# A change to a kernel

A Trainium2 kernel in raw Bass. Each change is traced through the code before it is run; then its result is given, and at the end why.

## The inputs

From the reference program:

~~~python
kernel_name = 'mk_xattn_ffn_d1_seqx_r4_555d32'
~~~

The reference program's inputs, by name, type and shape:

~~~text
x: float32 [4, 512, 512]
ctx_512: float32 [4, 512, 128]
L0_xattn_Wq: float32 [128, 128]
L0_xattn_Wk: float32 [128, 128]
L0_xattn_gamma_raw: float32 []
L0_ffn_gate_w: float32 [8, 512]
L0_ffn_w1: float32 [8, 352, 512]
L0_ffn_w2: float32 [8, 512, 352]
L0_ffn_w3: float32 [8, 352, 512]
L0_ffn_sw1: float32 [352, 512]
L0_ffn_sw2: float32 [512, 352]
L0_ffn_sw3: float32 [352, 512]
L0_ffn_expert_bias: float32 [8]
~~~

## The kernel

This version passes the check below. Parts that the changes do not touch are left out, as marked.

~~~python
from contextlib import ExitStack
import concourse.bass as bass
from concourse import mybir
ALU = mybir.AluOpType
ACT = mybir.ActivationFunctionType
AX = mybir.AxisListType
F32 = mybir.dt.float32
BF16 = mybir.dt.bfloat16
U32 = mybir.dt.uint32
I32 = mybir.dt.int32
P = 128
NB = 4
N = 512
D = 512
DC = 128
TOK = NB * N
TB = N // P
NT = NB * TB
DK = D // P
E = 8
HID = 352
HC = [(c, min(P, HID - c)) for c in range(0, HID, P)]
NH = len(HC)
TOPK_ATT = int(N * 0.3)
ROUNDS = (TOPK_ATT - 1) // 8
SIM_SCALE = 1.0 / (32.0 ** 0.5 * 4.0)
EPS = 1e-5
NEG = -3.0e38
GUESS = (0.35, 0.52, 0.70)
COUNTS = 3
AIM = float(TOPK_ATT - 4)
LEAST, MOST = float(TOPK_ATT - 8), float(TOPK_ATT - 1)
SLOTS = 2
REGION = TOK + P
U = 4
NR = -(-(TOK * SLOTS // P + E - 1) // U) * U
IDLE = NR - TOK * SLOTS // P
ROWS = E * REGION + IDLE * P
def xattn_moe_kernel(nc, x, ctxT, wqT, wkT, gamma, gate_wT, w1T, w3T, w2T, sw1T, sw3T, sw2T, bias, out):
    xs_dram = nc.dram_tensor("xs_sorted", (ROWS, D), BF16, kind="Internal").ap()
    ro_dram = nc.dram_tensor("routed_out", (NR * P, D), BF16, kind="Internal").ap()
    with ExitStack() as ctx:
        def sb(name, shape, dt=F32):
            return ctx.enter_context(nc.sbuf_tensor(name, shape, dt))
        def sem(name):
            return ctx.enter_context(nc.semaphore(name))
        bank = [ctx.enter_context(nc.psum_tensor(f"bank{i}", [P, 512], F32)) for i in range(8)]
# ... lines 48 to 53 left out
        ew1 = sb("ew1", [P, E, DK * HID], BF16)
        ew3 = sb("ew3", [P, E, DK * HID], BF16)
        ew2 = sb("ew2", [P, E, NH * D], BF16)
        xr = sb("xr", [P, NT, D])
# ... lines 58 to 60 left out
        S = sb("S", [P, 2, TB, N])
        A = sb("A", [P, TB, N])
        y = sb("y", [P, TB, D])
        yT = sb("yT", [P, 2, DK, N])
        work = sb("work", [P, 2, N])
        junk = sb("junk", [P, TB, N], BF16)
        junka = sb("junka", [P, N], BF16)
        sil = sb("sil", [P, 2, N])
        hsh = sb("hsh", [P, NH, N])
        xs = sb("xs", [P, 2, SLOTS, D], BF16)
        zrow = sb("zrow", [P, D], BF16)
        ident = sb("ident", [P, P])
        identb = sb("identb", [P, P], BF16)
        before = sb("before", [P, P], BF16)
# ... lines 75 to 77 left out
        ebase = sb("ebase", [P, E])
# ... lines 79 to 102 left out
        over = sb("over", [P, 2, TB], U32)
# ... lines 104 to 115 left out
        sc = sb("sc", [P, TB, E])
        scb = sb("scb", [P, TB, E])
        top = sb("top", [P, TB, 8])
        topi = sb("topi", [P, TB, 8], U32)
        topf = sb("topf", [P, TB, SLOTS])
        oh = sb("oh", [P, SLOTS, NT, E])
        shift = sb("shift", [P, E])
        outf = sb("outf", [P, SLOTS, NT])
        outu = sb("outu", [P, SLOTS, NT], U32)
        tmp8 = sb("tmp8", [P, SLOTS, TB, E])
        gate = sb("gate", [P, SLOTS, TB])
        Mb = sb("Mb", [P, TB, E], BF16)
        pos = sb("pos", [P, TB, E])
        posf = sb("posf", [P, SLOTS, NT])
        posu = sb("posu", [P, NT, SLOTS], U32)
        carry = sb("carry", [P, E])
        padf = sb("padf", [P, E])
# ... lines 133 to 135 left out
        ntl = sb("ntl", [P, E])
        cumm = sb("cumm", [P, E, E])
        cum = sb("cum", [P, E])
# ... lines 139 to 141 left out
        cprev = sb("cprev", [1, NR])
        ete = sb("ete", [1, NR])
        rowf = sb("rowf", [1, NR])
        etab = sb("etab", [1, NR], I32)
        rowtab = sb("rowtab", [1, NR], I32)
        def bf(v, shape_from, **kw):
            return v.bitcast(BF16).rearrange(shape_from, **kw)
        xin = bf(S[:, 0, 0:2, :].rearrange("p a n -> p (a n)"), "p (u d) -> p u d", u=U)
        osb = bf(S[:, 0, 2:4, :].rearrange("p a n -> p (a n)"), "p (u d) -> p u d", u=U)
        gb = bf(S[:, 1, 0:2, :].rearrange("p a n -> p (a n)"), "p (u k d) -> p u k d", u=2, k=SLOTS)
        xT = bf(S[:, 1, 2, :], "p (u c t) -> p u c t", u=2, c=DK)
        rsil = A[:, 0:2, 0:HID]
        rh = bf(A[:, 2, 0:NH * P], "p (u h) -> p u h", u=2)
# ... lines 155 to 162 left out
        consts = sem("consts")
# ... lines 164 to 193 left out
        sel_done = sem("sel_done")
        rank_mm = sem("rank_mm")
        pos_done = sem("pos_done")
        xs_done = sem("xs_done")
        scat = [sem(f"scat{i}") for i in range(2 * SLOTS)]
        zero_set = sem("zero_set")
        idle_zeroed = sem("idle_zeroed")
        pad_idx = sem("pad_idx")
        pad_out = sem("pad_out")
        tables = sem("tables")
        out_rows = sem("out_rows")
        g_mm = sem("g_mm")
        u_mm = sem("u_mm")
        sil_done = sem("sil_done")
        hsh_done = sem("hsh_done")
        so_mm = sem("so_mm")
        so_add = sem("so_add")
        xin_in = [sem(f"xin_in{i}") for i in range(U)]
        rx_mm = sem("rx_mm")
        rx_sb = sem("rx_sb")
        rg_mm = sem("rg_mm")
# ... lines 215 to 219 left out
        ro_mm = sem("ro_mm")
        ro_sb = sem("ro_sb")
        ro_out = [sem(f"ro_out{i}") for i in range(U)]
        got = [sem(f"got{i}") for i in range(2)]
        comb = sem("comb")
        stored = sem("stored")
        dve_step = sem("dve_step")
        block = ctx.enter_context(nc.Block())
        x_v = x.rearrange("(t p) d -> p t d", p=P)
        out_v = out.rearrange("(t p) d -> p t d", p=P)
        @block.sync
        def _(sp):
            sp.dma_start(wq[:, :], wqT).then_inc(qkw_in, 16)
            sp.dma_start(wk[:, :], wkT).then_inc(qkw_in, 16)
            sp.dma_start(hT[:, 0, :], ctxT[:, 0:N]).then_inc(ctx_in[0], 16)
            sp.dma_start(xr[:, 0:TB, :], x_v[:, 0:TB, :]).then_inc(x_in[0], 16)
            sp.dma_start(gam[:, 0:1], gamma.to_broadcast([P, 1])).then_inc(small_in, 16)
            sp.dma_start(biasb[:, :], bias.to_broadcast([P, E])).then_inc(small_in, 16)
            sp.dma_start(gw[:, :, :], gate_wT).then_inc(small_in, 16)
            sp.dma_start(hT[:, 1, :], ctxT[:, N:2 * N]).then_inc(ctx_in[1], 16)
            sp.dma_start(xr[:, TB:2 * TB, :], x_v[:, TB:2 * TB, :]).then_inc(x_in[1], 16)
            sp.dma_start(sw1[:, :, :], sw1T).then_inc(shared_in, 16)
            sp.dma_start(sw3[:, :, :], sw3T).then_inc(shared_in, 16)
            for c, (h0, hn) in enumerate(HC):
                sp.dma_start(sw2[0:hn, c, :], sw2T[h0:h0 + hn, :]).then_inc(shared_in, 16)
            for b in range(2, NB):
                sp.wait_ge(qk_mm, 2 * (b - 1))
                sp.dma_start(hT[:, b % 2, :], ctxT[:, b * N:(b + 1) * N]).then_inc(ctx_in[b], 16)
                sp.dma_start(xr[:, b * TB:(b + 1) * TB, :], x_v[:, b * TB:(b + 1) * TB, :]).then_inc(x_in[b], 16)
            sp.wait_ge(tables, 1)
            for s in scat:
                sp.wait_ge(s, 16 * NT // 2)
            sp.wait_ge(pad_out, 16 * E)
            sp.wait_ge(idle_zeroed, 16)
            def load(t, u):
                row = sp.value_load(rowtab[0:1, bass.ds(t, 1)], min_val=0, max_val=ROWS - P)
                sp.dma_start(xin[:, u, :], xs_dram[bass.ds(row, P), :]).then_inc(xin_in[u], 16)
            for u in range(U):
                load(u, u)
            with sp.Fori(1, NR // U) as it:
                for u in range(U):
                    sp.wait_ge(rx_mm, it * U + (u + 1 - U))
                    load(it * U + u, u)
            for g in range(NT):
                sp.wait_ge(comb, g + 1)
                sp.dma_start(out_v[:, g, :], xr[:, g, :]).then_inc(stored, 16)
            sp.wait_ge(stored, 16 * NT)
        @block.gpsimd
        def _(pool):
            g_ = nc.gpsimd
            g_.memset(ident[:, :], 0.0).then_inc(const_base, 1)
            g_.memset(before[:, :], 1.0).then_inc(const_base, 1)
            g_.memset(tri8[:, :, :], 1.0).then_inc(const_base, 1)
            g_.memset(zrow[:, :], 0.0).then_inc(zero_set, 1)
            g_.memset(onesb[:, :], 1.0).then_inc(consts, 1)
            g_.memset(mhalf[:, :], -0.5).then_inc(consts, 1)
            g_.memset(half[:, :], 0.5).then_inc(consts, 1)
            g_.memset(onef[:, :], 1.0).then_inc(consts, 1)
            g_.iota(iota8[:, :], [[1, E]], base=0, channel_multiplier=0,
                    allow_small_or_imprecise_dtypes=True).then_inc(consts, 1)
            g_.iota(iotap[:, :], [[0, 1]], base=0, channel_multiplier=1,
                    allow_small_or_imprecise_dtypes=True).then_inc(consts, 1)
            g_.iota(ebase[:, :], [[REGION, E]], base=0, channel_multiplier=0,
                    allow_small_or_imprecise_dtypes=True).then_inc(consts, 1)
            g_.iota(k128[:, :], [[P, TOK // P]], base=0, channel_multiplier=0,
                    allow_small_or_imprecise_dtypes=True).then_inc(consts, 1)
# ... lines 286 to 288 left out
            g_.affine_select(out=ident[:, :], in_=ident[:, :], compare_op=ALU.not_equal, fill=1.0,
                             base=0, pattern=[[-1, P]], channel_multiplier=1).then_inc(consts, 1)
            g_.affine_select(out=before[:, :], in_=before[:, :], compare_op=ALU.is_gt, fill=0.0,
                             base=0, pattern=[[1, P]], channel_multiplier=-1).then_inc(consts, 1)
            g_.affine_select(out=tri8[:, :, :], in_=tri8[:, :, :], compare_op=ALU.is_ge, fill=0.0,
                             base=0, pattern=[[1, E], [-1, E]], channel_multiplier=0).then_inc(consts, 1)
            pool.wait_ge(zero_set, 1)
            pool.dma_start(xs_dram[E * REGION:ROWS, :].rearrange("(t p) d -> p t d", p=P),
                           zrow[:, :].rearrange("p (t d) -> p t d", t=1).to_broadcast([P, IDLE, D])
                           ).then_inc(idle_zeroed, 16)
            def deviation(b):
                pool.wait_ge(var_s, b + 1)
                g_.tensor_tensor(sds[:, :], mvs[:, :, 1], half[:, :], ALU.pow).then_inc(std_s, 1)
            def inverse1(b):
                pool.wait_ge(var1, b + 1)
                g_.tensor_tensor(rs[:, :], ve[:, :], mhalf[:, :], ALU.pow).then_inc(rstd1, 1)
            def inverse2(b):
                pool.wait_ge(var2, b + 1)
                g_.tensor_tensor(rs2[:, :], ve2[:, :], mhalf[:, :], ALU.pow).then_inc(rstd2, 1)
# ... lines 308 to 314 left out
            for b in range(NB):
# ... lines 316 to 318 left out
                if b + 1 < NB:
                    deviation(b + 1)
                    inverse1(b + 1)
                pool.wait_ge(pos_done, b + 1)
                for i in range(TB):
                    g = b * TB + i
                    for k in range(SLOTS):
                        pool.wait_ge(xs_done, g * SLOTS + k + 1)
                        g_.indirect_dma_start(
                            xs_dram, bass.IndirectOffsetOnAxis(posu[:, g, k:k + 1], 0),
                            xs[:, g % 2, k, :], None).then_inc(scat[g % 2 * SLOTS + k], 16)
            pool.wait_ge(pad_idx, 1)
            for e in range(E):
                g_.indirect_dma_start(xs_dram, bass.IndirectOffsetOnAxis(padu[:, e:e + 1], 0),
                                      zrow[:, :], None).then_inc(pad_out, 16)
            pool.wait_ge(tables, 1)
            with pool.Fori(0, NR // U) as it:
                for u in range(U):
                    pool.wait_ge(ro_sb, it * U + (u + 1))
                    pool.dma_start(ro_dram[bass.ds((it * U + u) * P, P), :], osb[:, u, :]).then_inc(ro_out[u], 16)
            for s in ro_out:
                pool.wait_ge(s, 16 * (NR // U))
            pool.wait_ge(out_rows, 1)
            for g in range(NT):
                if g >= 2:
                    pool.wait_ge(comb, g - 1)
                for k in range(SLOTS):
                    g_.indirect_dma_start(gb[:, g % 2, k, :], None, ro_dram,
                                          bass.IndirectOffsetOnAxis(outu[:, k, g:g + 1], 0)).then_inc(got[g % 2], 16)
        @block.scalar
        def _(act):
            def qk_copy(b):
                for j, (dst, n) in enumerate(((qT, 0), (kT, 1))):
                    act.wait_ge(qk_mm, 2 * b + j + 1)
                    nc.scalar.copy(dst[:, :], bank[n][:, :]).then_inc(qk_sb, 1)
# ... lines 354 to 401 left out
            def scaled(b):
                act.wait_ge(gates, b + 1)
                for i in range(TB):
                    g = b * TB + i
                    for k in range(SLOTS):
                        if g >= 2:
                            act.wait_ge(scat[g % 2 * SLOTS + k], 16 * (g // 2))
                        nc.scalar.activation(xs[:, g % 2, k, :], y[:, i, :], ACT.Copy,
                                             scale=gate[:, k, i:i + 1]).then_inc(xs_done, 1)
            def silu_shared(b, c):
                n, hn = b * NH + c, HC[c][1]
                act.wait_ge(g_mm, n + 1)
                if n >= 2:
                    act.wait_ge(hsh_done, n - 1)
                nc.scalar.activation(sil[0:hn, n % 2, :], bank[4][0:hn, :], ACT.Silu).then_inc(sil_done, 1)
# ... lines 417 to 446 left out
            def silu_routed(t, u):
                act.wait_ge(rg_mm, t + 1)
                nc.scalar.activation(rsil[:, u % 2, :], bank[u % 2][:, 0:HID], ACT.Silu).then_inc(rs_done, 1)
            def out_routed(t, u):
                act.wait_ge(ro_mm, t + 1)
                nc.scalar.copy(osb[:, u % U, :], bank[6][:, :]).then_inc(ro_sb, 1)
            def step(it, u, first=False, second=False):
                t, v = it * U + u, (u - 1) % U
                if not first or u >= 2:
                    act.wait_ge(rh_done, t - 1)
                silu_routed(t, u)
                if first and u == 0:
                    return
                if u == 0 and not second:
                    act.wait_ge(ro_out[v], it * 16 - 16)
                elif u >= 1 and not first:
                    act.wait_ge(ro_out[v], it * 16)
                out_routed(t - 1, v)
# ... lines 465 to 474 left out
        def _(pe):
            def project(b):
                if b == 0:
                    pe.wait_ge(qkw_in, 32)
                pe.wait_ge(ctx_in[b], 16)
                for j, w in enumerate((wq, wk)):
                    if b >= 1:
                        pe.wait_ge(sim_sb, (b - 1) * TB + 3 + j)
                    nc.tensor.matmul(bank[j][:, :], w[:, :], hT[:, b % 2, :], start=True, stop=True).then_inc(qk_mm, 1)
            def similarity(b):
                pe.wait_ge(qk_sb, 2 * b + 2)
                for i in range(TB):
                    if i >= 2:
                        pe.wait_ge(sim_sb, b * TB + i - 1)
                    nc.tensor.matmul(bank[i % 2][:, :], qT[:, i * P:(i + 1) * P], kT[:, :],
                                     start=True, stop=True).then_inc(sim_mm, 1)
# ... lines 491 to 532 left out
            def shared_g(b, c):
                h0, hn = HC[c]
                n = b * NH + c
                if n == 0:
                    pe.wait_ge(shared_in, 16 * (2 + NH))
                if n >= 1:
                    pe.wait_ge(sil_done, n)
                if c == 0 and b >= 1:
                    pe.wait_ge(so_add, b * TB)
                for k in range(DK):
                    mm = nc.tensor.matmul(bank[4][0:hn, :], sw1[:, k, h0:h0 + hn], yT[:, b % 2, k, :],
                                          start=(k == 0), stop=(k == DK - 1))
                mm.then_inc(g_mm, 1)
            def shared_u(b, c):
                h0, hn = HC[c]
                n = b * NH + c
                if n >= 1:
                    pe.wait_ge(hsh_done, n)
                for k in range(DK):
                    mm = nc.tensor.matmul(bank[5][0:hn, :], sw3[:, k, h0:h0 + hn], yT[:, b % 2, k, :],
                                          start=(k == 0), stop=(k == DK - 1))
                mm.then_inc(u_mm, 1)
            def shared_out(b):
                pe.wait_ge(hsh_done, (b + 1) * NH)
                for i in range(TB):
                    if i >= 2:
                        pe.wait_ge(so_add, b * TB + i - 1)
                    for c, (h0, hn) in enumerate(HC):
                        mm = nc.tensor.matmul(bank[6 - 2 * (i % 2)][:, :], hsh[0:hn, c, i * P:(i + 1) * P],
                                              sw2[0:hn, c, :], start=(c == 0), stop=(c == NH - 1))
                    mm.then_inc(so_mm, 1)
            def flag_sum(b):
                pe.wait_ge(found_done, b + 1)
                nc.tensor.matmul(bank[7][0:1, 2 * TB * E + E:2 * TB * E + E + 1], found[:, :], onef[:, :],
                                 start=True, stop=True).then_inc(flag_mm, 1)
            project(0)
            pe.wait_ge(const_dve, 1)
            pe.wait_ge(consts, 12)
            similarity(0)
            project(1)
            similarity(1)
# ... lines 574 to 595 left out
                shared_g(NB - 1, c)
                shared_u(NB - 1, c)
            shared_out(NB - 1)
            def turn_x(t, u, turn):
                pe.wait_ge(xin_in[u], turn * 16 + 16)
                for c in range(DK):
                    mm = nc.tensor.transpose(bank[2 + u % 2][:, :].bitcast(BF16)[:, c * P:(c + 1) * P],
                                             xin[:, u, c * P:(c + 1) * P], identb[:, :])
                mm.then_inc(rx_mm, 1)
            def up(e, w, dst, u):
                for k in range(DK):
                    mm = nc.tensor.matmul(dst[:, 0:HID], xT[:, u % 2, k, :], w[:, e, k * HID:(k + 1) * HID],
                                          start=(k == 0), stop=(k == DK - 1))
                return mm
            def turn_h(u):
                for c in range(NH):
                    mm = nc.tensor.transpose(bank[7][:, :].bitcast(BF16)[:, c * P:(c + 1) * P],
                                             rh[:, u % 2, c * P:(c + 1) * P], identb[:, :])
                mm.then_inc(rt_mm, 1)
            def down(e):
                for c, (h0, hn) in enumerate(HC):
                    mm = nc.tensor.matmul(bank[6][:, :], rhT[0:hn, c, :], ew2[0:hn, e, c * D:(c + 1) * D],
                                          start=(c == 0), stop=(c == NH - 1))
                mm.then_inc(ro_mm, 1)
            def expert(t):
                return pe.value_load(etab[0:1, bass.ds(t, 1)], min_val=0, max_val=E - 1)
            def step(it, u, e1, e, first=False, last=False):
                t = it * U + u
                if not last:
                    if not first or u >= 1:
                        pe.wait_ge(rx_sb, t)
                    turn_x(t + 1, (u + 1) % U, it + (u + 1) // U)
                pe.wait_ge(rx_sb, t + 1)
                if not first or u >= 2:
                    pe.wait_ge(rs_done, t - 1)
                up(e, ew1, bank[u % 2], u).then_inc(rg_mm, 1)
                e2 = expert(t + 1) if u + 1 < U else None
                if not first or u >= 1:
                    pe.wait_ge(rh_done, t)
                    if not first or u >= 2:
                        pe.wait_ge(rt_sb, t - 1)
                    turn_h(u - 1)
                up(e, ew3, bank[4 + u % 2], u).then_inc(ru_mm, 1)
                if not first or u >= 1:
                    pe.wait_ge(rt_sb, t)
                    if not first or u >= 2:
                        pe.wait_ge(ro_sb, t - 1)
                    down(e1)
                return e2
            def turn(it, first=False, last=False):
                e1, e = None if first else expert(it * U - 1), expert(it * U)
                for u in range(U):
                    e1, e = e, step(it, u, e1, e, first=first, last=last and u == U - 1)
                return e1
            pe.wait_ge(tables, 1)
            pe.wait_ge(experts_in, 16 * E * (2 + NH))
            pe.wait_ge(const_dve, 2)
            pe.wait_ge(so_add, NT)
            turn_x(0, 0, 0)
            turn(0, first=True)
            with pe.Fori(1, NR // U - 1) as it:
                turn(it)
            e1 = turn(NR // U - 1, last=True)
            t = NR
            pe.wait_ge(rh_done, t)
            pe.wait_ge(rt_sb, t - 1)
            turn_h(U - 1)
            pe.wait_ge(rt_sb, t)
            pe.wait_ge(ro_sb, t - 1)
            down(e1)
        @block.vector
        def _(dve):
            steps = [0]
            def mark(ins):
                steps[0] += 1
                return ins.then_inc(dve_step, 1)
            def settle():
                dve.wait_ge(dve_step, steps[0])
# ... lines 674 to 818 left out
            def coefficients2(b):
                dve.wait_ge(rstd2, b + 1)
                v_.scalar_tensor_tensor(nm2[:, :], rs2[:, :], -1.0, mv2[:, :, 0], ALU.mult, ALU.mult).then_inc(coef2, 1)
            def route(b):
# ... lines 823 to 833 left out
                settle()
                io = iota8[:, :].rearrange("p (t e) -> p t e", t=1).to_broadcast([P, TB, E])
                for k in range(SLOTS):
                    mark(v_.tensor_tensor(oh[:, k, b * TB:(b + 1) * TB, :], io, topf[:, :, k:k + 1].to_broadcast([P, TB, E]), ALU.is_equal))
                settle()
                if b >= 1:
                    dve.wait_ge(xs_done, b * TB * SLOTS)
                v_.tensor_tensor(Mb[:, :, :], oh[:, 0, b * TB:(b + 1) * TB, :], oh[:, 1, b * TB:(b + 1) * TB, :], ALU.add).then_inc(sel_done, 1)
                for k in range(SLOTS):
                    mark(v_.tensor_tensor(tmp8[:, k, :, :], oh[:, k, b * TB:(b + 1) * TB, :], sc[:, :, :], ALU.mult))
                settle()
                v_.tensor_reduce(gate[:, :, :].rearrange("p k t -> p (k t)"),
                                 tmp8[:, :, :, :].rearrange("p k t e -> p (k t) e"), AX.X, ALU.add).then_inc(gates, 1)
            def place(b):
                dve.wait_ge(rank_mm, b + 1)
# ... lines 849 to 851 left out
                mark(v_.tensor_tensor(pos[:, :, :], bank[7][:, o:2 * o].rearrange("p (t e) -> p t e", e=E), cb, ALU.add))
                settle()
                for k in range(SLOTS):
                    mark(v_.tensor_tensor(tmp8[:, k, :, :], oh[:, k, b * TB:(b + 1) * TB, :], pos[:, :, :], ALU.mult))
                mark(v_.tensor_tensor(carry[:, :], carry[:, :], bank[7][:, 2 * o:2 * o + E], ALU.add))
                settle()
                mark(v_.tensor_reduce(posf[:, :, b * TB:(b + 1) * TB], tmp8[:, :, :, :], AX.X, ALU.add))
                settle()
                v_.tensor_copy(posu[:, b * TB:(b + 1) * TB, :].rearrange("p t k -> p k t"), posf[:, :, b * TB:(b + 1) * TB]).then_inc(pos_done, 1)
            def mult_shared(b, c):
                n, hn = b * NH + c, HC[c][1]
                dve.wait_ge(sil_done, n + 1)
                dve.wait_ge(u_mm, n + 1)
                if b >= 1:
                    dve.wait_ge(so_mm, b * TB)
                v_.tensor_tensor(hsh[0:hn, c, :], sil[0:hn, n % 2, :], bank[5][0:hn, :], ALU.mult).then_inc(hsh_done, 1)
            def add_shared(b, tiles=range(TB)):
                for i in tiles:
                    g = b * TB + i
                    dve.wait_ge(so_mm, g + 1)
                    v_.tensor_tensor(xr[:, g, :], xr[:, g, :], bank[6 - 2 * (i % 2)][:, :], ALU.add).then_inc(so_add, 1)
            def make_tables():
# ... lines 874 to 877 left out
                KT = TOK // P
# ... lines 879 to 897 left out
                settle()
                mark(v_.tensor_tensor(cprev[:, :], tnum[:, :], cprev[:, :], ALU.subtract))
                mark(v_.tensor_scalar(et[:, :], et[:, :], float(REGION), None, ALU.mult))
                mark(v_.tensor_copy(etab[:, :], ete[:, :]))
                settle()
                mark(v_.scalar_tensor_tensor(rowf[:, :], cprev[:, :], float(P), et[:, :], ALU.mult, ALU.add))
                settle()
                v_.tensor_copy(rowtab[:, :], rowf[:, :]).then_inc(tables, 1)
            def output_rows():
                mark(v_.tensor_tensor(shift[:, :], cum[:, :], ntl[:, :], ALU.subtract))
                settle()
                mark(v_.scalar_tensor_tensor(shift[:, :], shift[:, :], float(P), ebase[:, :], ALU.mult, ALU.subtract))
                settle()
                mark(v_.tensor_tensor(oh[:, :, :, :].rearrange("p k t e -> p (k t) e"),
                                      oh[:, :, :, :].rearrange("p k t e -> p (k t) e"),
                                      shift[:, :].rearrange("p (t e) -> p t e", t=1).to_broadcast([P, SLOTS * NT, E]), ALU.mult))
                settle()
                mark(v_.tensor_reduce(outf[:, :, :], oh[:, :, :, :], AX.X, ALU.add))
                settle()
                mark(v_.tensor_tensor(outf[:, :, :], outf[:, :, :], posf[:, :, :], ALU.add))
                settle()
                v_.tensor_copy(outu[:, :, :], outf[:, :, :]).then_inc(out_rows, 1)
            dve.wait_ge(gamma_sig, 1)
            mark(v_.tensor_scalar(gam[:, 2:3], gam[:, 1:2], -1.0, 1.0, ALU.mult, ALU.add))
            mark(v_.tensor_scalar(gam[:, 3:4], gam[:, 1:2], 0.5, None, ALU.mult))
            dve.wait_ge(consts, 12)
            mark(v_.tensor_copy(carry[:, :], ebase[:, :]))
            v_.tensor_copy(identb[:, :], ident[:, :]).then_inc(const_dve, 1)
            settle()
            search_start(0)
# ... lines 928 to 954 left out
            mult_shared(NB - 2, 2)
            add_shared(NB - 2)
            make_tables()
            output_rows()
            for c in range(NH):
                mult_shared(NB - 1, c)
            add_shared(NB - 1)
            def out_x(t, u):
                dve.wait_ge(rx_mm, t + 1)
                v_.tensor_copy(xT[:, u % 2, :, :].rearrange("p c t -> p (c t)"),
                               bank[2 + u % 2][:, :].bitcast(BF16)[:, 0:DK * P]).then_inc(rx_sb, 1)
            def out_h(t):
                dve.wait_ge(rt_mm, t + 1)
                v_.tensor_copy(rhT[:, :, :].rearrange("p c t -> p (c t)"),
                               bank[7][:, :].bitcast(BF16)[:, 0:NH * P]).then_inc(rt_sb, 1)
            def mult(t, u):
                dve.wait_ge(rs_done, t + 1)
                dve.wait_ge(ru_mm, t + 1)
                v_.tensor_tensor(rh[:, u % 2, 0:HID], rsil[:, u % 2, :], bank[4 + u % 2][:, 0:HID], ALU.mult).then_inc(rh_done, 1)
            def step(it, u, first=False, last=False):
                t = it * U + u
                if not last:
                    if not first or u >= 1:
                        dve.wait_ge(ru_mm, t)
                    out_x(t + 1, u + 1)
                if not first or u >= 1:
                    if not first or u >= 2:
                        dve.wait_ge(ro_mm, t - 1)
                    out_h(t - 1)
                if not first or u >= 2:
                    dve.wait_ge(rt_mm, t - 1)
                mult(t, u)
            dve.wait_ge(so_add, NT)
            v_.memset(A[:, 2, 0:NH * P], 0.0).then_inc(const_dve, 1)
            dve.wait_ge(const_dve, 2)
            out_x(0, 0)
            for u in range(U):
                step(0, u, first=True)
            with dve.Fori(1, NR // U - 1) as it:
                for u in range(U):
                    step(it, u)
            for u in range(U):
                step(NR // U - 1, u, last=(u == U - 1))
            dve.wait_ge(ro_mm, NR - 1)
            out_h(NR - 1)
            for g in range(NT):
                dve.wait_ge(got[g % 2], 32 * (g // 2 + 1))
                mark(v_.tensor_tensor(xr[:, g, :], xr[:, g, :], gb[:, g % 2, 0, :], ALU.add))
                settle()
                v_.tensor_tensor(xr[:, g, :], xr[:, g, :], gb[:, g % 2, 1, :], ALU.add).then_inc(comb, 1)
def kernel(x, ctx_512, L0_xattn_Wq, L0_xattn_Wk, L0_xattn_gamma_raw, L0_ffn_gate_w, L0_ffn_w1, L0_ffn_w2, L0_ffn_w3,
           L0_ffn_sw1, L0_ffn_sw2, L0_ffn_sw3, L0_ffn_expert_bias):
    import numpy as np
    import concourse.bacc as bacc
    from concourse.bass_utils import run_bass_kernel_spmd
    def up(w):
        return np.ascontiguousarray(np.asarray(w).T.reshape(DK, P, -1).transpose(1, 0, 2))
# ... lines 1012 to 1027 left out
    args = [nc.dram_tensor(name, a.shape, mybir.dt.from_np(a.dtype), kind="ExternalInput").ap()
            for name, a in arrays.items()]
    out = nc.dram_tensor("out", (TOK, D), F32, kind="ExternalOutput").ap()
# ... lines 1031 to 1034 left out
~~~

## The check

Each version is built for the chip and then run in the instruction-level simulator with its race detector on. The run must end, and the outputs must be finite and agree with the reference within bounds. A version can fail by a data race, a semaphore race, a deadlock, NaN or inf, wrong values, a read of memory that it has not written, or a refusal by the build. The simulator fills memory that was never written with NaN and refuses most reads of bytes that still belong to an earlier tile.

## Change 1, to the kernel above

~~~diff
--- before.py
+++ after.py
@@ -33,12 +33,14 @@
 SLOTS = 2
 REGION = TOK + P
 U = 4
-NR = -(-(TOK * SLOTS // P + E - 1) // U) * U
+V = 8
+ID = 2
+NR = -(-(TOK * SLOTS // P + E - 1) // V) * V
 IDLE = NR - TOK * SLOTS // P
 ROWS = E * REGION + IDLE * P
 def xattn_moe_kernel(nc, x, ctxT, wqT, wkT, gamma, gate_wT, w1T, w3T, w2T, sw1T, sw3T, sw2T, bias, out):
-    xs_dram = nc.dram_tensor("xs_sorted", (ROWS, D), BF16, kind="Internal").ap()
-    ro_dram = nc.dram_tensor("routed_out", (NR * P, D), BF16, kind="Internal").ap()
+    xs_dram = nc.dram_tensor("xs_sorted", (ROWS, D + ID), BF16, kind="Internal").ap()
+    ro_dram = nc.dram_tensor("routed_out", (TOK * SLOTS + P, D), BF16, kind="Internal").ap()
     with ExitStack() as ctx:
         def sb(name, shape, dt=F32):
             return ctx.enter_context(nc.sbuf_tensor(name, shape, dt))
@@ -67,8 +69,10 @@
         junka = sb("junka", [P, N], BF16)
         sil = sb("sil", [P, 2, N])
         hsh = sb("hsh", [P, NH, N])
-        xs = sb("xs", [P, 2, SLOTS, D], BF16)
-        zrow = sb("zrow", [P, D], BF16)
+        xs = sb("xs", [P, 2, SLOTS, D + ID], BF16)
+        zrow = sb("zrow", [P, D + ID], BF16)
+        ids = sb("ids", [P, NT, SLOTS], U32)
+        rid = sb("rid", [P, V], U32)
         ident = sb("ident", [P, P])
         identb = sb("identb", [P, P], BF16)
         before = sb("before", [P, P], BF16)
@@ -118,15 +122,12 @@
         top = sb("top", [P, TB, 8])
         topi = sb("topi", [P, TB, 8], U32)
         topf = sb("topf", [P, TB, SLOTS])
-        oh = sb("oh", [P, SLOTS, NT, E])
-        shift = sb("shift", [P, E])
-        outf = sb("outf", [P, SLOTS, NT])
-        outu = sb("outu", [P, SLOTS, NT], U32)
+        oh = sb("oh", [P, SLOTS, TB, E])
         tmp8 = sb("tmp8", [P, SLOTS, TB, E])
         gate = sb("gate", [P, SLOTS, TB])
         Mb = sb("Mb", [P, TB, E], BF16)
         pos = sb("pos", [P, TB, E])
-        posf = sb("posf", [P, SLOTS, NT])
+        posf = sb("posf", [P, SLOTS, TB])
         posu = sb("posu", [P, NT, SLOTS], U32)
         carry = sb("carry", [P, E])
         padf = sb("padf", [P, E])
@@ -142,13 +143,17 @@
         cprev = sb("cprev", [1, NR])
         ete = sb("ete", [1, NR])
         rowf = sb("rowf", [1, NR])
-        etab = sb("etab", [1, NR], I32)
+        place8 = sb("place8", [1, V])
+        word = sb("word", [1, NR // V])
+        words = sb("words", [1, NR // V], I32)
         rowtab = sb("rowtab", [1, NR], I32)
         def bf(v, shape_from, **kw):
             return v.bitcast(BF16).rearrange(shape_from, **kw)
-        xin = bf(S[:, 0, 0:2, :].rearrange("p a n -> p (a n)"), "p (u d) -> p u d", u=U)
-        osb = bf(S[:, 0, 2:4, :].rearrange("p a n -> p (a n)"), "p (u d) -> p u d", u=U)
-        gb = bf(S[:, 1, 0:2, :].rearrange("p a n -> p (a n)"), "p (u k d) -> p u k d", u=2, k=SLOTS)
+        xin = S[:, 0, :, :].bitcast(BF16)[:, :, 0:D + ID]
+        osb = bf(S[:, 1, 0:2, :].rearrange("p a n -> p (a n)"), "p (u d) -> p u d", u=U)
+        back = [bf(yT[:, :, :, :].rearrange("p a c n -> p (a c n)"), "p (t k d) -> p t k d", t=NT // 2, k=SLOTS),
+                ew1[:, :, :].rearrange("p e n -> p (e n)")[:, 0:NT // 2 * SLOTS * D].rearrange(
+                    "p (t k d) -> p t k d", t=NT // 2, k=SLOTS)]
         xT = bf(S[:, 1, 2, :], "p (u c t) -> p u c t", u=2, c=DK)
         rsil = A[:, 0:2, 0:HID]
         rh = bf(A[:, 2, 0:NH * P], "p (u h) -> p u h", u=2)
@@ -197,11 +202,11 @@
         xs_done = sem("xs_done")
         scat = [sem(f"scat{i}") for i in range(2 * SLOTS)]
         zero_set = sem("zero_set")
+        id_set = sem("id_set")
         idle_zeroed = sem("idle_zeroed")
         pad_idx = sem("pad_idx")
         pad_out = sem("pad_out")
         tables = sem("tables")
-        out_rows = sem("out_rows")
         g_mm = sem("g_mm")
         u_mm = sem("u_mm")
         sil_done = sem("sil_done")
@@ -220,7 +225,8 @@
         ro_mm = sem("ro_mm")
         ro_sb = sem("ro_sb")
         ro_out = [sem(f"ro_out{i}") for i in range(U)]
-        got = [sem(f"got{i}") for i in range(2)]
+        back_in = [sem(f"back_in{i}") for i in range(NT // 2)]
+        sum_mm = sem("sum_mm")
         comb = sem("comb")
         stored = sem("stored")
         dve_step = sem("dve_step")
@@ -258,22 +264,37 @@
                 load(u, u)
             with sp.Fori(1, NR // U) as it:
                 for u in range(U):
-                    sp.wait_ge(rx_mm, it * U + (u + 1 - U))
+                    sp.wait_ge(rx_sb, it * U + (u + 1 - U))
                     load(it * U + u, u)
-            for g in range(NT):
-                sp.wait_ge(comb, g + 1)
-                sp.dma_start(out_v[:, g, :], xr[:, g, :]).then_inc(stored, 16)
-            sp.wait_ge(stored, 16 * NT)
+            for s in ro_out:
+                sp.wait_ge(s, 16 * (NR // U))
+            ro_v = ro_dram[0:TOK * SLOTS, :].rearrange("(t p k) d -> p t k d", p=P, k=SLOTS)
+            for h in range(NT // 2):
+                g = 2 * h
+                if g == 0:
+                    sp.wait_ge(so_mm, NT)
+                if g == NT // 2:
+                    sp.wait_ge(rg_mm, NR)
+                sp.dma_start(back[g // (NT // 2)][:, g % (NT // 2):g % (NT // 2) + 2, :, :],
+                             ro_v[:, g:g + 2, :, :]).then_inc(back_in[h], 16)
+            for h in range(NT // 2):
+                sp.wait_ge(comb, 2 * h + 2)
+                sp.dma_start(out_v[:, 2 * h:2 * h + 2, :], xr[:, 2 * h:2 * h + 2, :]).then_inc(stored, 16)
+            sp.wait_ge(stored, 16 * NT // 2)
         @block.gpsimd
         def _(pool):
             g_ = nc.gpsimd
             g_.memset(ident[:, :], 0.0).then_inc(const_base, 1)
             g_.memset(before[:, :], 1.0).then_inc(const_base, 1)
             g_.memset(tri8[:, :, :], 1.0).then_inc(const_base, 1)
-            g_.memset(zrow[:, :], 0.0).then_inc(zero_set, 1)
+            g_.memset(zrow[:, 0:D], 0.0).then_inc(zero_set, 1)
+            g_.iota(zrow[:, D:D + ID].bitcast(U32), [[0, 1]], base=TOK * SLOTS, channel_multiplier=1).then_inc(zero_set, 1)
+            g_.iota(ids[:, :, :], [[SLOTS * P, NT], [1, SLOTS]], base=0, channel_multiplier=SLOTS).then_inc(zero_set, 1)
             g_.memset(onesb[:, :], 1.0).then_inc(consts, 1)
             g_.memset(mhalf[:, :], -0.5).then_inc(consts, 1)
             g_.memset(half[:, :], 0.5).then_inc(consts, 1)
+            for u in range(V):
+                g_.memset(place8[:, u:u + 1], float(E ** u)).then_inc(consts, 1)
             g_.memset(onef[:, :], 1.0).then_inc(consts, 1)
             g_.iota(iota8[:, :], [[1, E]], base=0, channel_multiplier=0,
                     allow_small_or_imprecise_dtypes=True).then_inc(consts, 1)
@@ -292,9 +313,9 @@
                              base=0, pattern=[[1, P]], channel_multiplier=-1).then_inc(consts, 1)
             g_.affine_select(out=tri8[:, :, :], in_=tri8[:, :, :], compare_op=ALU.is_ge, fill=0.0,
                              base=0, pattern=[[1, E], [-1, E]], channel_multiplier=0).then_inc(consts, 1)
-            pool.wait_ge(zero_set, 1)
+            pool.wait_ge(zero_set, 3)
             pool.dma_start(xs_dram[E * REGION:ROWS, :].rearrange("(t p) d -> p t d", p=P),
-                           zrow[:, :].rearrange("p (t d) -> p t d", t=1).to_broadcast([P, IDLE, D])
+                           zrow[:, :].rearrange("p (t d) -> p t d", t=1).to_broadcast([P, IDLE, D + ID])
                            ).then_inc(idle_zeroed, 16)
             def deviation(b):
                 pool.wait_ge(var_s, b + 1)
@@ -324,6 +345,8 @@
                     g = b * TB + i
                     for k in range(SLOTS):
                         pool.wait_ge(xs_done, g * SLOTS + k + 1)
+                        g_.tensor_copy(xs[:, g % 2, k, D:D + ID].bitcast(U32), ids[:, g, k:k + 1]).then_inc(id_set, 1)
+                        pool.wait_ge(id_set, g * SLOTS + k + 1)
                         g_.indirect_dma_start(
                             xs_dram, bass.IndirectOffsetOnAxis(posu[:, g, k:k + 1], 0),
                             xs[:, g % 2, k, :], None).then_inc(scat[g % 2 * SLOTS + k], 16)
@@ -331,20 +354,12 @@
             for e in range(E):
                 g_.indirect_dma_start(xs_dram, bass.IndirectOffsetOnAxis(padu[:, e:e + 1], 0),
                                       zrow[:, :], None).then_inc(pad_out, 16)
-            pool.wait_ge(tables, 1)
-            with pool.Fori(0, NR // U) as it:
-                for u in range(U):
-                    pool.wait_ge(ro_sb, it * U + (u + 1))
-                    pool.dma_start(ro_dram[bass.ds((it * U + u) * P, P), :], osb[:, u, :]).then_inc(ro_out[u], 16)
-            for s in ro_out:
-                pool.wait_ge(s, 16 * (NR // U))
-            pool.wait_ge(out_rows, 1)
-            for g in range(NT):
-                if g >= 2:
-                    pool.wait_ge(comb, g - 1)
-                for k in range(SLOTS):
-                    g_.indirect_dma_start(gb[:, g % 2, k, :], None, ro_dram,
-                                          bass.IndirectOffsetOnAxis(outu[:, k, g:g + 1], 0)).then_inc(got[g % 2], 16)
+            with pool.Fori(0, NR // V) as it:
+                for u in range(V):
+                    pool.wait_ge(ro_sb, it * V + (u + 1))
+                    pool.wait_ge(tables, 1)
+                    g_.indirect_dma_start(ro_dram, bass.IndirectOffsetOnAxis(rid[:, u:u + 1], 0),
+                                          osb[:, u % U, :], None).then_inc(ro_out[u % U], 16)
         @block.scalar
         def _(act):
             def qk_copy(b):
@@ -406,7 +421,7 @@
                     for k in range(SLOTS):
                         if g >= 2:
                             act.wait_ge(scat[g % 2 * SLOTS + k], 16 * (g // 2))
-                        nc.scalar.activation(xs[:, g % 2, k, :], y[:, i, :], ACT.Copy,
+                        nc.scalar.activation(xs[:, g % 2, k, 0:D], y[:, i, :], ACT.Copy,
                                              scale=gate[:, k, i:i + 1]).then_inc(xs_done, 1)
             def silu_shared(b, c):
                 n, hn = b * NH + c, HC[c][1]
@@ -567,7 +582,7 @@
                                  start=True, stop=True).then_inc(flag_mm, 1)
             project(0)
             pe.wait_ge(const_dve, 1)
-            pe.wait_ge(consts, 12)
+            pe.wait_ge(consts, 12 + V)
             similarity(0)
             project(1)
             similarity(1)
@@ -596,11 +611,11 @@
                 shared_g(NB - 1, c)
                 shared_u(NB - 1, c)
             shared_out(NB - 1)
-            def turn_x(t, u, turn):
-                pe.wait_ge(xin_in[u], turn * 16 + 16)
+            def turn_x(it, u):
+                pe.wait_ge(xin_in[u % U], it * (16 * V // U) + 16 * (u // U + 1))
                 for c in range(DK):
                     mm = nc.tensor.transpose(bank[2 + u % 2][:, :].bitcast(BF16)[:, c * P:(c + 1) * P],
-                                             xin[:, u, c * P:(c + 1) * P], identb[:, :])
+                                             xin[:, u % U, c * P:(c + 1) * P], identb[:, :])
                 mm.then_inc(rx_mm, 1)
             def up(e, w, dst, u):
                 for k in range(DK):
@@ -617,19 +632,20 @@
                     mm = nc.tensor.matmul(bank[6][:, :], rhT[0:hn, c, :], ew2[0:hn, e, c * D:(c + 1) * D],
                                           start=(c == 0), stop=(c == NH - 1))
                 mm.then_inc(ro_mm, 1)
-            def expert(t):
-                return pe.value_load(etab[0:1, bass.ds(t, 1)], min_val=0, max_val=E - 1)
+            words_of = [pe.alloc_register(f"experts{j}") for j in range(NR // V)]
+            def experts():
+                w = pe.snap(words_of[0], min_val=0, max_val=E ** V - 1)
+                return [(w >> 3 * u) & (E - 1) for u in range(V)]
             def step(it, u, e1, e, first=False, last=False):
-                t = it * U + u
+                t = it * V + u
                 if not last:
                     if not first or u >= 1:
                         pe.wait_ge(rx_sb, t)
-                    turn_x(t + 1, (u + 1) % U, it + (u + 1) // U)
+                    turn_x(it, u + 1)
                 pe.wait_ge(rx_sb, t + 1)
                 if not first or u >= 2:
                     pe.wait_ge(rs_done, t - 1)
                 up(e, ew1, bank[u % 2], u).then_inc(rg_mm, 1)
-                e2 = expert(t + 1) if u + 1 < U else None
                 if not first or u >= 1:
                     pe.wait_ge(rh_done, t)
                     if not first or u >= 2:
@@ -641,28 +657,42 @@
                     if not first or u >= 2:
                         pe.wait_ge(ro_sb, t - 1)
                     down(e1)
-                return e2
+            before_last = pe.alloc_register("last_expert")
             def turn(it, first=False, last=False):
-                e1, e = None if first else expert(it * U - 1), expert(it * U)
-                for u in range(U):
-                    e1, e = e, step(it, u, e1, e, first=first, last=last and u == U - 1)
-                return e1
-            pe.wait_ge(tables, 1)
+                e1 = None if first else pe.snap(before_last, min_val=0, max_val=E - 1)
+                for u, e in enumerate(experts()):
+                    step(it, u, e1, e, first=first, last=last and u == V - 1)
+                    e1 = e
+                pe.reg_alu(before_last, words_of[0], 3 * (V - 1), ALU.logical_shift_right)
+                for j in range(NR // V - 1):
+                    pe.reg_mov(words_of[j], words_of[j + 1])
             pe.wait_ge(experts_in, 16 * E * (2 + NH))
             pe.wait_ge(const_dve, 2)
             pe.wait_ge(so_add, NT)
-            turn_x(0, 0, 0)
+            pe.wait_ge(tables, 1)
+            for j, w in enumerate(words_of):
+                pe.reg_load(w, words[0:1, j:j + 1])
+            turn_x(0, 0)
             turn(0, first=True)
-            with pe.Fori(1, NR // U - 1) as it:
+            with pe.Fori(1, NR // V - 1) as it:
                 turn(it)
-            e1 = turn(NR // U - 1, last=True)
+            turn(NR // V - 1, last=True)
             t = NR
             pe.wait_ge(rh_done, t)
             pe.wait_ge(rt_sb, t - 1)
-            turn_h(U - 1)
+            turn_h(V - 1)
             pe.wait_ge(rt_sb, t)
             pe.wait_ge(ro_sb, t - 1)
-            down(e1)
+            down(pe.snap(before_last, min_val=0, max_val=E - 1))
+            pe.wait_ge(ro_sb, NR)
+            for g in range(NT):
+                pe.wait_ge(back_in[g // 2], 16)
+                if g >= 4:
+                    pe.wait_ge(comb, g - 3)
+                for k in range(SLOTS):
+                    mm = nc.tensor.matmul(bank[g % 4][:, :], identb[:, :], back[g // (NT // 2)][:, g % (NT // 2), k, :],
+                                          start=(k == 0), stop=(k == SLOTS - 1))
+                mm.then_inc(sum_mm, 1)
         @block.vector
         def _(dve):
             steps = [0]
@@ -834,13 +864,13 @@
                 settle()
                 io = iota8[:, :].rearrange("p (t e) -> p t e", t=1).to_broadcast([P, TB, E])
                 for k in range(SLOTS):
-                    mark(v_.tensor_tensor(oh[:, k, b * TB:(b + 1) * TB, :], io, topf[:, :, k:k + 1].to_broadcast([P, TB, E]), ALU.is_equal))
+                    mark(v_.tensor_tensor(oh[:, k, :, :], io, topf[:, :, k:k + 1].to_broadcast([P, TB, E]), ALU.is_equal))
                 settle()
                 if b >= 1:
                     dve.wait_ge(xs_done, b * TB * SLOTS)
-                v_.tensor_tensor(Mb[:, :, :], oh[:, 0, b * TB:(b + 1) * TB, :], oh[:, 1, b * TB:(b + 1) * TB, :], ALU.add).then_inc(sel_done, 1)
+                v_.tensor_tensor(Mb[:, :, :], oh[:, 0, :, :], oh[:, 1, :, :], ALU.add).then_inc(sel_done, 1)
                 for k in range(SLOTS):
-                    mark(v_.tensor_tensor(tmp8[:, k, :, :], oh[:, k, b * TB:(b + 1) * TB, :], sc[:, :, :], ALU.mult))
+                    mark(v_.tensor_tensor(tmp8[:, k, :, :], oh[:, k, :, :], sc[:, :, :], ALU.mult))
                 settle()
                 v_.tensor_reduce(gate[:, :, :].rearrange("p k t -> p (k t)"),
                                  tmp8[:, :, :, :].rearrange("p k t e -> p (k t) e"), AX.X, ALU.add).then_inc(gates, 1)
@@ -852,12 +882,12 @@
                 mark(v_.tensor_tensor(pos[:, :, :], bank[7][:, o:2 * o].rearrange("p (t e) -> p t e", e=E), cb, ALU.add))
                 settle()
                 for k in range(SLOTS):
-                    mark(v_.tensor_tensor(tmp8[:, k, :, :], oh[:, k, b * TB:(b + 1) * TB, :], pos[:, :, :], ALU.mult))
+                    mark(v_.tensor_tensor(tmp8[:, k, :, :], oh[:, k, :, :], pos[:, :, :], ALU.mult))
                 mark(v_.tensor_tensor(carry[:, :], carry[:, :], bank[7][:, 2 * o:2 * o + E], ALU.add))
                 settle()
-                mark(v_.tensor_reduce(posf[:, :, b * TB:(b + 1) * TB], tmp8[:, :, :, :], AX.X, ALU.add))
-                settle()
-                v_.tensor_copy(posu[:, b * TB:(b + 1) * TB, :].rearrange("p t k -> p k t"), posf[:, :, b * TB:(b + 1) * TB]).then_inc(pos_done, 1)
+                mark(v_.tensor_reduce(posf[:, :, :], tmp8[:, :, :, :], AX.X, ALU.add))
+                settle()
+                v_.tensor_copy(posu[:, b * TB:(b + 1) * TB, :].rearrange("p t k -> p k t"), posf[:, :, :]).then_inc(pos_done, 1)
             def mult_shared(b, c):
                 n, hn = b * NH + c, HC[c][1]
                 dve.wait_ge(sil_done, n + 1)
@@ -898,29 +928,19 @@
                 settle()
                 mark(v_.tensor_tensor(cprev[:, :], tnum[:, :], cprev[:, :], ALU.subtract))
                 mark(v_.tensor_scalar(et[:, :], et[:, :], float(REGION), None, ALU.mult))
-                mark(v_.tensor_copy(etab[:, :], ete[:, :]))
+                mark(v_.tensor_tensor(ete[:, :].rearrange("p (j u) -> p j u", u=V), ete[:, :].rearrange("p (j u) -> p j u", u=V),
+                                      place8[:, :].rearrange("p (j u) -> p j u", j=1).to_broadcast([1, NR // V, V]), ALU.mult))
                 settle()
                 mark(v_.scalar_tensor_tensor(rowf[:, :], cprev[:, :], float(P), et[:, :], ALU.mult, ALU.add))
+                mark(v_.tensor_reduce(word[:, :], ete[:, :].rearrange("p (j u) -> p j u", u=V), AX.X, ALU.add))
+                settle()
+                mark(v_.tensor_copy(words[:, :], word[:, :]))
                 settle()
                 v_.tensor_copy(rowtab[:, :], rowf[:, :]).then_inc(tables, 1)
-            def output_rows():
-                mark(v_.tensor_tensor(shift[:, :], cum[:, :], ntl[:, :], ALU.subtract))
-                settle()
-                mark(v_.scalar_tensor_tensor(shift[:, :], shift[:, :], float(P), ebase[:, :], ALU.mult, ALU.subtract))
-                settle()
-                mark(v_.tensor_tensor(oh[:, :, :, :].rearrange("p k t e -> p (k t) e"),
-                                      oh[:, :, :, :].rearrange("p k t e -> p (k t) e"),
-                                      shift[:, :].rearrange("p (t e) -> p t e", t=1).to_broadcast([P, SLOTS * NT, E]), ALU.mult))
-                settle()
-                mark(v_.tensor_reduce(outf[:, :, :], oh[:, :, :, :], AX.X, ALU.add))
-                settle()
-                mark(v_.tensor_tensor(outf[:, :, :], outf[:, :, :], posf[:, :, :], ALU.add))
-                settle()
-                v_.tensor_copy(outu[:, :, :], outf[:, :, :]).then_inc(out_rows, 1)
             dve.wait_ge(gamma_sig, 1)
             mark(v_.tensor_scalar(gam[:, 2:3], gam[:, 1:2], -1.0, 1.0, ALU.mult, ALU.add))
             mark(v_.tensor_scalar(gam[:, 3:4], gam[:, 1:2], 0.5, None, ALU.mult))
-            dve.wait_ge(consts, 12)
+            dve.wait_ge(consts, 12 + V)
             mark(v_.tensor_copy(carry[:, :], ebase[:, :]))
             v_.tensor_copy(identb[:, :], ident[:, :]).then_inc(const_dve, 1)
             settle()
@@ -955,12 +975,12 @@
             mult_shared(NB - 2, 2)
             add_shared(NB - 2)
             make_tables()
-            output_rows()
             for c in range(NH):
                 mult_shared(NB - 1, c)
             add_shared(NB - 1)
-            def out_x(t, u):
+            def out_x(t, u, it=0):
                 dve.wait_ge(rx_mm, t + 1)
+                v_.tensor_copy(rid[:, u % V:u % V + 1], xin[:, u % U, D:D + ID].bitcast(U32))
                 v_.tensor_copy(xT[:, u % 2, :, :].rearrange("p c t -> p (c t)"),
                                bank[2 + u % 2][:, :].bitcast(BF16)[:, 0:DK * P]).then_inc(rx_sb, 1)
             def out_h(t):
@@ -972,10 +992,14 @@
                 dve.wait_ge(ru_mm, t + 1)
                 v_.tensor_tensor(rh[:, u % 2, 0:HID], rsil[:, u % 2, :], bank[4 + u % 2][:, 0:HID], ALU.mult).then_inc(rh_done, 1)
             def step(it, u, first=False, last=False):
-                t = it * U + u
+                t = it * V + u
                 if not last:
                     if not first or u >= 1:
                         dve.wait_ge(ru_mm, t)
+                    if not first:
+                        dve.wait_ge(ro_out[(u + 1) % U], it * (16 * V // U) + 16 * ((u + 1) // U - 1))
+                    elif u + 1 == V:
+                        dve.wait_ge(ro_out[0], 16)
                     out_x(t + 1, u + 1)
                 if not first or u >= 1:
                     if not first or u >= 2:
@@ -988,20 +1012,18 @@
             v_.memset(A[:, 2, 0:NH * P], 0.0).then_inc(const_dve, 1)
             dve.wait_ge(const_dve, 2)
             out_x(0, 0)
-            for u in range(U):
+            for u in range(V):
                 step(0, u, first=True)
-            with dve.Fori(1, NR // U - 1) as it:
-                for u in range(U):
+            with dve.Fori(1, NR // V - 1) as it:
+                for u in range(V):
                     step(it, u)
-            for u in range(U):
-                step(NR // U - 1, u, last=(u == U - 1))
+            for u in range(V):
+                step(NR // V - 1, u, last=(u == V - 1))
             dve.wait_ge(ro_mm, NR - 1)
             out_h(NR - 1)
             for g in range(NT):
-                dve.wait_ge(got[g % 2], 32 * (g // 2 + 1))
-                mark(v_.tensor_tensor(xr[:, g, :], xr[:, g, :], gb[:, g % 2, 0, :], ALU.add))
-                settle()
-                v_.tensor_tensor(xr[:, g, :], xr[:, g, :], gb[:, g % 2, 1, :], ALU.add).then_inc(comb, 1)
+                dve.wait_ge(sum_mm, g + 1)
+                v_.tensor_tensor(xr[:, g, :], xr[:, g, :], bank[g % 4][:, :], ALU.add).then_inc(comb, 1)
 def kernel(x, ctx_512, L0_xattn_Wq, L0_xattn_Wk, L0_xattn_gamma_raw, L0_ffn_gate_w, L0_ffn_w1, L0_ffn_w2, L0_ffn_w3,
            L0_ffn_sw1, L0_ffn_sw2, L0_ffn_sw3, L0_ffn_expert_bias):
     import numpy as np
~~~

### Trace

1. Hunks in order.
- `V = 8`, `ID = 2`; `NR` = ceil(39/8)·8 = 40, `IDLE` = 8. `xs_dram` rows are 514 wide; `ro_dram` has 4224 rows.
- `xs`, `zrow` widen; new `ids`, `rid [P, 8]`.
- `oh`, `posf` shrink to one batch; `shift`, `outf`, `outu` go.
- `etab` gives way to `place8`, `word`, `words`; `xin` is `S[:, 0]`, `osb` is `S[:, 1, 0:2]`; `back` aliases `yT` and `ew1`.
- Semaphores `id_set`, `back_in`, `sum_mm` added; `out_rows`, `got` removed.
- SP: reload waits on `rx_sb`; loads `back`; stores in pairs.
- Pool: `zrow` id, `ids`, `place8`, `zero_set` 3; id copy before each scatter; indirect scatter into `ro_dram` by `rid`.
- ACT: `scaled` writes `0:D`.
- PE: `consts` 12 + V, `turn_x` counts, register words, summing matmuls in banks 0–3.
- DVE: `oh`/`posf` indices, `words`, `rid` copy, `ro_out` waits, final add from PSUM.

2. Constants. Eight new `consts` increments match `12 + V` on PE and DVE. `zero_set` gets three increments, and Pool waits for 3 before reading `zrow` or `ids`. `ids[p, g, k]` = 256g + 2p + k, which is row `(t p k)` of `ro_v` with t = g. The `zrow` id is 4096 + p, at most 4223, inside 4224 rows.

3. Id copy into `xs[:, g % 2, k, D:D + ID]`. Can it overwrite bytes an earlier scatter still reads? ACT waits `scat[...] >= 16 * (g // 2)` before the write that raises `xs_done`, and Pool waits `xs_done` before the copy. The scatter then follows `pool.wait_ge(id_set, g * SLOTS + k + 1)`. Each slot is 1028 bytes, so the U32 view at +1024 is 4-byte aligned within the tensor.

4. Loads and `turn_x`. Load t goes to slot t%4 and leaves `xin_in[t%4]` at 16·(t//4 + 1). `turn_x(it, u)` waits 32·it + 16·(u//4 + 1): (0,0) gives 16; (0,8) is t = 8, 48; (4,7) is t = 39, 160. All match. SP load t waits `rx_sb >= t - 3`, the `xT` copy of tile t−4, which waited on `rx_mm`, so the PE read of the slot is complete. The DVE `rid` copy from the same slot carries no increment; it precedes the `xT` copy on the same engine. The Trainium skill, page "PSUM — Partial Sum Buffer", calls the VectorE queue strict FIFO, which gives issue order; whether the later increment also covers the earlier read is not stated. This stays open as a possible report at t = 4.

5. `rid` write against Pool's read. Pool reads `rid[:, u]` after `ro_sb >= t + 1`, which follows `ro_mm`, `rt_sb`, `rh_done`, `ru_mm` and `rx_sb >= t + 1`. The chain again reaches the unmarked `rid` copy only through the next DVE instruction. The Trainium skill, page "VectorE: DVE Perf Modes", warns that consecutive DVE instructions give no data-visibility fence. Same open point as step 4.

6. `rid` overwrite. Writing tile T = t+1 needs the scatter of T−8 done, which is `ro_out[T%4] >= 16·(T//4 − 1)`. The wait is 32·it + 16·((u+1)//4 − 1): it = 1, u = 0 gives T = 9, 16, scatter 1; it = 1, u = 7 gives T = 16, 48, scatter 8; first turn T = 8 waits `ro_out[0] >= 16`. Counts match. Can that value be overshot by a second scatter in flight on the same semaphore? ACT writes `osb` for tile t−1 only after `ro_out[v]` shows the scatter four tiles back complete, so the next increment source is issued after the awaited value is reached. ACT still counts in turns of U, and t//4 per slot is unchanged; its driver lines are left out. No cycle: DVE at step t needs scatter t−7, which needs `down(t−7)` and other work of earlier tiles.

7. Scatters into `ro_dram`. Are destinations disjoint across DMAs? Real rows carry unique ids. Pad rows, written from `zrow` through `padu`, and idle rows carry 4096 + p. Routed tiles number at most 39 of 40, and every expert whose count is not a multiple of 128 ends in a tile with pad rows. The trailing tiles are idle if `make_tables` (partly left out) points them at the idle rows, which `IDLE` rows in `ROWS` and SP's wait on `idle_zeroed` indicate. An idle tile writes all of rows 4096–4223. Pool waits only `ro_sb` and `tables` before each scatter. Scatter t is ordered after scatter t−4 through ACT's `ro_out` wait, but not after t−1, t−2 or t−3. Tile 39 (idle) and tile 38 (idle, or the last expert's padded tile) therefore write common rows with nothing between them. The Trainium skill, page "DMA: Bandwidth & Descriptors", states that two DMAs through one queue are not ordered; only the completion semaphore orders them. This is a write-write race in DRAM on dump rows, harmless to values but unordered. Even if the detector tracks an indirect DMA by its whole destination, scatters 0 and 1 would conflict sooner; the `xs_dram` scatters have disjoint real rows and say nothing for this case.

8. Within one tile, are the ids unique? The pad scatter writes `zrow` partition p to row `padu[p, e]`, so 128 pad rows hold distinct ids and a tile holds a subset. No duplicate inside one DMA follows from the printed lines.

9. Expert words. `ete`·8^u summed over 8 is at most 8^8 − 1 = 2^24 − 1, exact in fp32. `settle()` separates multiply, reduce and copy, and `tables` rises after `words` settles. PE loads five registers after `pe.wait_ge(tables, 1)`. `before_last` takes bits 21–23, the expert of u = 7, before the shift down of `words_of`. The loop runs it = 1..3, so words 1..3 and then 4 reach position 0. Register budget and the legality of a computed `e` as a matmul offset cannot be settled from the printed lines; a build refusal is possible.

10. Tail. SP waits each `ro_out >= 160`, ten scatters per slot. `back[0]` is 16 KiB, exactly `yT`; SP waits `so_mm >= 16`, after all `yT` reads by PE. `back[1]` takes 8192 of 11264 elements of `ew1`, after `rg_mm >= 40`. PE waits `ro_sb >= 40`; banks 0–1 were read by ACT before that increment, banks 2–3 by `out_x` before `rx_sb`. Reuse waits `comb >= g − 3`. Stores: eight DMAs, `16 * NT // 2` = 128.

11. Shrunk `oh`, `posf`: both live on DVE behind `settle()`; the call order of `route` and `place` is left out. With `output_rows` gone, `out_rows` and `got` have no remaining waiter. SBUF shrinks slightly.

12. Weighing. No deadlock or wrong value follows from the counts. A build refusal over registers is possible but unsupported by any printed line. The unmarked `rid` copy is a possible race met early. The overlapping dump-row scatters are unordered on every schedule with adjacent padded or idle tiles. The forecast is a data race, most firmly on `ro_dram` rows 4096–4223.

Verdict before the run: it fails with a data race (chance of passing: 33 in 100).

### Result

The version failed with a data race.

~~~text
RaceCondition: Single-core race (core 0)
WRITE(routed_out) without proper synchronization with prior op WRITE(routed_out) that updates ro_out0 to 64, but this WRITE only waited on ro_out0 >= 48. Both are SDMA packets (numbered per (queue, engine) ring, over the whole run, in the order their producers registered them): prior is packet #93 on SWDGE queue 0 (qPoolDynamic) engine 15; current is packet #95 on SWDGE queue 0 (qPoolDynamic) engine 8: different SDMA engines of one queue, and nothing but a waited semaphore orders packets across engines. Remedy: wait the earlier DMA's semaphore before issuing the later one, or keep every packet [cut]
Prior Instruction I-622 :  PL DMACopy out=[dt.bfloat16@routed_out_set:[[512, 4224], [1, 512]]] in=[dt.bfloat16@S_set+4096:[[8192, 128], [1, 512]], dt.uint32@rid_set+4:[[8, 128], [1, 1]], R[Pool_last_index_620]] queue=qPoolDynamic mode=Copy oob_is_err=True cce_op=AluOpType.bypass single_packet=False ant_dge_precooked=False  update:S[ro_out0]+=16
Current Instruction I-636 :  PL DMACopy out=[dt.bfloat16@routed_out_set:[[512, 4224], [1, 512]]] in=[dt.bfloat16@S_set+5120:[[8192, 128], [1, 512]], dt.uint32@rid_set+6:[[8, 128], [1, 1]], R[Pool_last_index_634]] queue=qPoolDynamic mode=Copy oob_is_err=True cce_op=AluOpType.bypass single_packet=False ant_dge_precooked=False  update:S[ro_out2]+=16
~~~

## Trying a fix

Step 7 found it: in I-622, `rid_set+4` and `ro_out0` 64 mean tile 12; I-636 (`rid_set+6`) is tile 14, knowing only `ro_out0 >= 48`. Shared dump rows require a completion wait between scatters; separate rows per tile would need more id rows. The message's remedy is cut.

~~~diff
--- before.py
+++ after.py
@@ -361,4 +361,5 @@
                     g_.indirect_dma_start(ro_dram, bass.IndirectOffsetOnAxis(rid[:, u:u + 1], 0),
                                           osb[:, u % U, :], None).then_inc(ro_out[u % U], 16)
+                    pool.wait_ge(ro_out[u % U], it * (16 * V // U) + 16 * (u // U + 1))
         @block.scalar
         def _(act):
~~~

Tile t waits for 16·(t//4 + 1) on its own semaphore: tile 12 waits 64, tile 39 waits 160. Every scatter has therefore landed before Pool issues the next, on whichever engine. The following increment of the same semaphore is issued after this wait, so it cannot race. No cycle arises, because a scatter's completion needs nothing later. The summing tail and its `back` loads have not yet been reached and remain the main risk. Chance of passing: 84 in 100.

The patched version passed the check.

The run confirms that waiting for each scatter's completion removes the report; the patched version was not run on a chip. The wait adds more order than needed: it also separates scatters whose rows are disjoint, giving up the overlap of a scatter with the ones after it.

## Why change 1 failed

The message gives the rule that step 7 had named: a shared queue does not order the writes of two DMAs; a waited completion semaphore does. Before the change no such wait was needed between tiles, because each tile stored its own 128 rows at `(it * U + u) * P`.

The message names no row, but the ids of real rows are all distinct, so the racing rows are dump rows. `ro_v` reads only rows `0:TOK * SLOTS`, so they reach no output; only the checker objects (chip not run).

The trace in hindsight. Step 7 decided it. Its example pair, tiles 38 and 39, rested on the partly left-out `make_tables`; the report came earlier, at tiles 12 and 14. The reported pair also shows that the detector does not treat the whole destination as written, or scatters 0 and 1 would have conflicted.

Step 5 is false in "only through the next DVE instruction": the chain also passes `rh_done` and `rt_sb`, raised by the later DVE instructions in `mult` and `out_h`.

The `rid` doubts of steps 4 and 5 drew no report in the patched version, which keeps those lines; that settles nothing for the chip. The build accepted step 9's registers.

To carry over. When a direct store becomes an indirect scatter keyed by an id carried in each row, list the ids that pad and idle rows carry. If two scatters can name the same row, check that the later one is ordered after a wait on the earlier one's completion semaphore, directly or through another engine, or give them separate rows.
